# A change to a kernel

A Trainium2 kernel in raw Bass. Each change is traced through the code before it is run; then its result is given, and at the end why.

## The inputs

From the reference program:

~~~python
kernel_name = 'mk_lm_tower_d1_tok_ids512_r4_6e5a39'
~~~

The reference program's inputs, by name, type and shape:

~~~text
x: int32 [2, 1024]
mask_BS_i1_0: int32 [2, 1024]
itok_BS_0_999: int32 [2, 1024]
itok_BS_0_63: int32 [2, 1024]
mask_BS_i0_1: int32 [2, 1024]
mask_BS_b0_1: bool [2, 1024]
L0_tok_emb: float32 [128, 192]
L0_tok_Wq: float32 [2, 192, 192]
L0_tok_bq: float32 [2, 192]
L0_tok_Wk: float32 [2, 192, 192]
L0_tok_bk: float32 [2, 192]
L0_tok_Wv: float32 [2, 192, 192]
L0_tok_bv: float32 [2, 192]
L0_tok_Wo: float32 [2, 192, 192]
L0_tok_bo: float32 [2, 192]
L0_tok_W1: float32 [2, 768, 192]
L0_tok_b1: float32 [2, 768]
L0_tok_W2: float32 [2, 192, 768]
L0_tok_b2: float32 [2, 192]
L0_tok_g1: float32 [2, 192]
L0_tok_beta1: float32 [2, 192]
L0_tok_g2: float32 [2, 192]
L0_tok_beta2: float32 [2, 192]
L0_tok_gf: float32 [192]
L0_tok_betaf: float32 [192]
L0_tok_Wc: float32 [128, 192]
L0_tok_bc: float32 [128]
L0_attn_decay_logit: float32 [128]
L0_attn_W_out: float32 [128, 128]
L0_attn_b_out: float32 [128]
L0_attn_conv_w: float32 [128, 1, 5]
L0_attn_conv_b: float32 [128]
L0_attn_ln1_g: float32 [128]
L0_attn_ln1_b: float32 [128]
L0_attn_ln2_g: float32 [128]
L0_attn_ln2_b: float32 [128]
L0_attn_W1: float32 [256, 128]
L0_attn_b1: float32 [256]
L0_attn_W2: float32 [128, 256]
L0_attn_b2: float32 [128]
L0_ffn_Wg: float32 [128, 8]
L0_ffn_bg: float32 [8]
L0_ffn_W1: float32 [8, 128, 512]
L0_ffn_b1: float32 [8, 512]
L0_ffn_W2: float32 [8, 512, 128]
L0_ffn_b2: float32 [8, 128]
~~~

## The kernel

This version passes the check below. Parts that the changes do not touch are left out, as marked.

~~~python
from contextlib import ExitStack
import numpy as np
import concourse.bass as bass
from concourse import mybir
ALU = mybir.AluOpType
ACT = mybir.ActivationFunctionType
AX = mybir.AxisListType
F32 = mybir.dt.float32
BF16 = mybir.dt.bfloat16
F16 = mybir.dt.float16
F32R = mybir.dt.float32r
I32 = mybir.dt.int32
U8 = mybir.dt.uint8
P = 128
B, T = 2, 1024
NB = T // P
CH = 512
NC = T // CH
BPC = CH // P
L, D, H, FF = 2, 192, 12, 768
DH = D // H
DLO, DHI = P, D - P
DM = 128
HID = 256
KC = 5
E, EH = 8, 512
EPS = 1e-5
BAND_OUT = -1e9
KB_HI, KB_LO = -9984.0, -16.0
Q_ROWS = ((0, 16, 32), (48, 64), (80,))
K_ROWS = ((0, 48, 80), (16, 64), (32,))
NPIECE = 96
R_BIAS = 96
R_FULL = 98
R_MAX = 100
K_NAT = 100
K_ALL = 103
VW = 3 * DH + 1
HH = H // 2
LEAD = 20
PV_LAG = 4
PARTS = ((0, 0), (0, 1), (1, 0))
RING = 6
U = NB * H
def window(n):
    return [m for m in (n - 1, n, n + 1) if 0 <= m < NB]
def program(nc, x, pad, emb, wqkv, wo, w1, w2, rw, lnl, lnf, wc, ident, band, cols, decay, convw, wout, bo2,
            ln12, aw1, ab1, aw2, ab2, wg, bg, mw1, mb1, mw2, mb2, qrows, krows, out):
    with ExitStack() as ctx:
        def sb(name, shape, dt):
            return ctx.enter_context(nc.sbuf_tensor(name, shape, dt))
        work_sems = []
        def sem(name, work=True):
            s = ctx.enter_context(nc.semaphore(name))
            if work:
                work_sems.append(s)
            return s
        ps = [ctx.enter_context(nc.psum_tensor(f"bank{i}", [P, CH], F32)) for i in range(8)]
        psb = [p[:, :].bitcast(BF16) for p in ps]
        vst = sb("vst", [P, NB, H, VW], BF16)
        xa = sb("xa", [P, T], F32)
        xb = sb("xb", [P, T], F32)
        ata = sb("ata", [P, T], F32)
        atb = sb("atb", [P, T], F32)
# ... lines 65 to 79 left out
        idf = sb("idf", [P, P], F32)
# ... lines 81 to 85 left out
        ones = sb("ones", [P, P], F32)
# ... lines 87 to 93 left out
        q0s = sb("q0s", [P, H, H], BF16)
        v0b = sb("v0b", [P, H, DH], F32)
        v0t = sb("v0t", [P, 2, H, DH], F32)
        nmx = sb("nmx", [P, 3, H], F32)
        nm = sb("nm", [P, H], F32)
        nmr = sb("nmr", [P, H], F32)
        mcat = sb("mcat", [P, 3, H], BF16)
        mtr = sb("mtr", [3 * H, 2, P], BF16)
        dg0 = sb("dg0", [P, 4, H], F32)
        eg = sb("eg", [P, 4, H], F32)
        pvt = sb("pvt", [P, 2, 4, HH, DH], F32)
        den = sb("den", [P, 2, 2, HH], F32)
        att = sb("att", [P, 2, D], F32)
        fst = sb("fst", [H, 4], F32)
        f1 = sb("f1", [P, NB, H], F16)
        f2 = sb("f2", [P, NB, H], F16)
        og = sb("og", [H, 3, D], F32)
# ... lines 111 to 134 left out
        with ExitStack() as layers:
            def lsb(name, shape, dt):
                return layers.enter_context(nc.sbuf_tensor(name, shape, dt))
            stack = lsb("stack", [P, 2 * H, T], BF16)
# ... lines 139 to 150 left out
        with ExitStack() as retention:
            def rsb(name, width):
                return retention.enter_context(nc.sbuf_tensor(name, [P, width], F32))[:, :]
# ... lines 154 to 165 left out
        pfull = hid[0:H, 0:4, :].rearrange("p (i a) b -> p i (a b)", i=2)
# ... lines 167 to 181 left out
        dve_own = sem("dve_own")
# ... lines 183 to 199 left out
        v0_mm = sem("v0_mm")
        v0_ready = sem("v0_ready")
        nat_mm = sem("nat_mm")
        max_done = sem("max_done")
        sg_mm = sem("sg_mm")
        m_ready = sem("m_ready")
        mt_mm = sem("mt_mm")
        mt_copied = sem("mt_copied")
        m_in = [sem(f"m_in{i}") for i in range(2)]
        dg_ready = sem("dg_ready")
# ... lines 210 to 212 left out
        p1_ready = sem("p1_ready")
        p2_pool = sem("p2_pool")
        p2_dve = sem("p2_dve")
        pv_mm = sem("pv_mm")
        pvg_ready = sem("pvg_ready")
        comb = sem("comb")
        at_mm = sem("at_mm")
        at_copied = sem("at_copied")
        f_mm = sem("f_mm")
# ... lines 222 to 226 left out
        f2_ready = sem("f2_ready")
        og_mm = sem("og_mm")
        og_ready = sem("og_ready")
        oc_mm = sem("oc_mm")
        oc_copied = sem("oc_copied")
# ... lines 232 to 266 left out
        ROUNDS = 1 + L + 1
        class Link:
            def __init__(self, eng, own):
                self.eng, self.own, self.count = eng, own, 0
            def link(self, ins):
                self.count += 1
                ins.then_inc(self.own, 1)
                self.eng.wait_ge(self.own, self.count)
            def restart(self):
                self.count = 0
        class Stages:
            def __init__(self, eng):
                self.eng, self.count = eng, 0
            def meet(self):
                self.arrive()
                self.pass_()
            def arrive(self):
                self.count += 1
                self.eng.drain().then_inc(stage, 1)
            def pass_(self):
                self.eng.wait_ge(stage, 4 * self.count)
            def restart(self):
                self.count = 0
        def end_round(eng, r, clears=False):
            eng.drain().then_inc(arrive, 1)
            eng.wait_ge(arrive, 5 * r + 5)
            eng.sem_inc(spare, 1)
            if clears:
                eng.sem_clear(range(first, last + 1))
            eng.drain().then_inc(go, 1)
            eng.wait_ge(go, 5 * r + 5)
            eng.sem_inc(spare, 1)
        def blk(n, k=1):
            return slice(n * P, (n + k) * P)
        def half(b):
            return slice(b * HH, (b + 1) * HH)
# ... lines 303 to 305 left out
            def load_qkv(l):
                w = wqkv[bass.ds(l, 1), :, :].rearrange("o k n -> (o k) n")
                sp.dma_start(wqa[:, :], w[0:DLO, :]).then_inc(wqkv_in, 16)
                sp.dma_start(wqb[0:DHI + 1, :], w[DLO:D + 1, :]).then_inc(wqkv_in, 16)
            def load_rest(l):
                o = wo[bass.ds(l, 1), :, :].rearrange("o k n -> (o k) n")
                a = w1[bass.ds(l, 1), :, :].rearrange("o k n -> (o k) n")
                b = w2[bass.ds(l, 1), :, :].rearrange("o k n -> (o k) n")
                r = rw[bass.ds(l, 1), :, :].rearrange("o k n -> (o k) n")
                g = lnl[bass.ds(l, 1), :, :].rearrange("o k n -> (o k) n")
                for dst, src in ((woa[:, :], o[0:DLO, :]), (wob[0:DHI + 1, :], o[DLO:D + 1, :]),
                                 (w1a[:, :], a[0:DLO, :]), (w1b[0:DHI + 1, :], a[DLO:D + 1, :]),
                                 (w2s[:, :, :], b.rearrange("(j p) n -> p j n", p=P)),
                                 (rwb[0:DHI + 1, :], r[DLO:D + 1, :]),
                                 (lna[:, :], g[0:DLO, :]), (lnb[0:DHI, :], g[DLO:D, :])):
                    sp.dma_start(dst, src).then_inc(wrest_in, 16)
# ... lines 322 to 371 left out
        def _(pool):
# ... lines 373 to 386 left out
            def rstd_of(j):
                pool.wait_ge(y_stats, j + 1)
                ch.link(nc.gpsimd.tensor_tensor(ve[:, j % 4:j % 4 + 1], mv[:, j % 4, 1:2], epst[:, :], ALU.add))
                nc.gpsimd.tensor_tensor(rstd[:, j % 4:j % 4 + 1], ve[:, j % 4:j % 4 + 1], colc[:, 3:4],
                                        ALU.pow).then_inc(y_rstd, 1)
            def split_weights(e):
                nc.gpsimd.tensor_copy(w1r[:, e % 2, 0, :], mw1s[:, e, :])
                ch.link(nc.gpsimd.tensor_copy(w2r[:, e % 2, 0, :, :], mw2s[:, e, :, :]))
                nc.gpsimd.tensor_tensor(w1r[:, e % 2, 1, :], mw1s[:, e, :], w1r[:, e % 2, 0, :].bitcast(F32),
                                        ALU.subtract)
                nc.gpsimd.tensor_tensor(w2r[:, e % 2, 1, :, :], mw2s[:, e, :, :], w2r[:, e % 2, 0, :, :].bitcast(F32),
                                        ALU.subtract).then_inc(w_split, 1)
            with pool.Fori(0, B) as b:
                end_round(pool, b * ROUNDS, True)
                with pool.Fori(0, L) as l:
# ... lines 402 to 404 left out
                    for s in range(U + 18):
                        u = s - 1
                        if 0 <= u < U and u % 4 != 3:
                            pool.wait_ge(p1_ready, u + 1)
                            if u >= RING:
                                pool.wait_ge(pv_mm, u - RING + 1)
                            w = len(window(u // H)) * P
                            nc.gpsimd.tensor_tensor(p2[:, u % RING, 0:w], p32[:, u % RING, 0:w], p1[:, u % RING, 0:w],
                                                    ALU.subtract).then_inc(p2_pool, 1)
                        n, r = divmod(s, H)
                        for g, at in ((0, 0), (1, 6)):
# ... lines 416 to 457 left out
        def _(act):
# ... lines 459 to 465 left out
            def norm_out(j, k, dst, gb):
                act.wait_ge(z_mm, j + 1)
                bank = ps[4 + j % 2]
                for i, (d, (g, o)) in enumerate(zip(dst, gb)):
                    ins = nc.scalar.activation(d, bank[0:d.shape[0], i * P:(i + 1) * P], ACT.Identity, bias=o, scale=g)
                ins.then_inc(ln_out, 1)
            def norm_out_d(n):
                act.wait_ge(z_mm, NB + n + 1)
                nc.scalar.activation(xn[:, 2 + n * P:2 + (n + 1) * P], ps[4 + n % 2][:, 0:P], ACT.Identity,
                                     bias=l12[:, 1:2], scale=l12[:, 0:1]).then_inc(ln_out, 1)
            with act.Fori(0, B) as b:
# ... lines 477 to 481 left out
                with act.Fori(0, L) as l:
                    sg.restart()
                    for n in range(NB):
# ... lines 485 to 498 left out
                        nc.scalar.activation(vst[:, n, :, DH:2 * DH],
                                             resv[:, n % 2, :].rearrange("p (h d) -> p h d", d=DH),
                                             ACT.Copy).then_inc(v_p2, 1)
                    for k in range(0, 2 * H, 2):
                        act.wait_ge(tr_mm, k + 1)
                        nc.scalar.activation(stack[0:NPIECE, k, :], psb[4 + k % 4][0:NPIECE, :],
                                             ACT.Copy).then_inc(ev_act, 1)
                    sg.meet()
                    for s in range(-LEAD, U + 18):
                        if s == -LEAD + 4:
                            act.wait_ge(f_max, 1)
                            nc.scalar.activation(pfull[:, 0, 0:CH], ps[2][0:H, :], ACT.Exp, bias=fst[:, 0:1],
                                                 accum_out=fst[:, 1:2]).then_inc(f_exp, 1)
                            nc.scalar.activation(pfull[:, 0, CH:T], ps[3][0:H, :], ACT.Exp, bias=fst[:, 0:1],
                                                 accum_out=fst[:, 2:3]).then_inc(f_exp, 1)
                        if s == -LEAD + 10:
                            act.wait_ge(ft_mm, 1)
                            nc.scalar.activation(f1[:, :, :], ps[4][:, 0:NB * H].rearrange("p (n h) -> p n h", h=H),
                                                 ACT.Copy).then_inc(f1_ready, 1)
                        if s == -1:
                            act.wait_ge(oc_mm, 1)
                            nc.scalar.activation(ata[:, 0:1], ps[4][:, 0:1], ACT.Copy)
                            nc.scalar.activation(atb[0:DHI, 0:1], ps[4][0:DHI, 8:9], ACT.Copy).then_inc(oc_copied, 1)
                        for n in range(NB):
                            if s == H * n - 5:
                                act.wait_ge(mt_mm, n + 1)
                                if n >= 2:
                                    act.wait_ge(m_in[n % 2], 48 * (n // 2))
                                nc.scalar.activation(mtr[:, n % 2, :], psb[5][0:3 * H, 64:64 + P],
                                                     ACT.Copy).then_inc(mt_copied, 1)
                                act.wait_ge(dg_ready, n + 1)
                                nc.scalar.activation(eg[:, n % 4, :], dg0[:, n % 4, :], ACT.Exp).then_inc(eg_ready, 1)
                        if 0 <= s < U:
                            w = len(window(s // H)) * P
# ... lines 533 to 610 left out
        def _(dve):
# ... lines 612 to 618 left out
            def stats(j, src, wait=True):
                if wait:
                    dve.wait_ge(y_mm, j + 1)
                ch.link(nc.vector.bn_stats(stt_[:, j % 4, :], src))
                nc.vector.bn_aggr(mv[:, j % 4, :], stt_[:, j % 4, :]).then_inc(y_stats, 1)
            def normed(j, src, dst):
                dve.wait_ge(y_rstd, j + 1)
                return nc.vector.tensor_scalar(dst, src, mv[:, j % 4, 0:1], rstd[:, j % 4:j % 4 + 1],
                                               ALU.subtract, ALU.mult)
            def chunk(t, j):
                return t[:, (j % NC) * CH:(j % NC + 1) * CH]
            def heads(t):
                return t.rearrange("p (h d) -> p h d", d=DH)
            with dve.Fori(0, B) as b:
# ... lines 633 to 644 left out
                with dve.Fori(0, L) as l:
# ... lines 646 to 670 left out
                    for k in range(1, 2 * H, 2):
                        dve.wait_ge(tr_mm, k + 1)
                        nc.vector.tensor_copy(stack[0:NPIECE, k, :], psb[4 + k % 4][0:NPIECE, :]).then_inc(ev_dve, 1)
                    sg.meet()
                    nc.vector.tensor_scalar(k0s[0:K_NAT, :], stack[0:K_NAT, H:2 * H, 0], colc[0:K_NAT, 1:2], None, ALU.mult)
                    nc.vector.tensor_scalar(q0s[0:K_NAT, :, :].rearrange("p a b -> p (a b)")[:, 0:H * H:H + 1],
                                            stack[0:K_NAT, 0:H, 0], colc[0:K_NAT, 1:2], colc[0:K_NAT, 2:3],
                                            ALU.mult, ALU.add).then_inc(glob_ready, 1)
                    dve.wait_ge(v0_mm, 1)
                    for g in range(2):
                        v = ps[6 + g][:, 0:HH * VW].rearrange("p (h w) -> p h w", w=VW)
                        ch.link(nc.vector.tensor_copy(v0t[:, 0, half(g), :], v[:, :, 2 * DH:3 * DH]))
                        ch.link(nc.vector.tensor_tensor(v0t[:, 1, half(g), :], v[:, :, DH:2 * DH],
                                                        v0t[:, 0, half(g), :], ALU.add))
                        ins = nc.vector.tensor_tensor(v0b[:, half(g), :], v[:, :, 0:DH], v0t[:, 1, half(g), :], ALU.add)
                    ins.then_inc(v0_ready, 1)
                    for s in range(-LEAD, U + 18):
                        if s == -LEAD + 3:
                            dve.wait_ge(f_mm, 2)
                            nc.vector.tensor_reduce(fst[:, 2:3], ps[2][0:H, :], AX.X, ALU.max, negate=True)
                            ch.link(nc.vector.tensor_reduce(fst[:, 3:4], ps[3][0:H, :], AX.X, ALU.max, negate=True))
                            nc.vector.tensor_tensor(fst[:, 0:1], fst[:, 2:3], fst[:, 3:4], ALU.min).then_inc(f_max, 1)
                        if s == -LEAD + 7:
                            dve.wait_ge(f_exp, 2)
                            ch.link(nc.vector.tensor_tensor(fst[:, 3:4], fst[:, 1:2], fst[:, 2:3], ALU.add))
                            ch.link(nc.vector.reciprocal(fst[:, 3:4], fst[:, 3:4]))
                            nc.vector.tensor_scalar(pfull[:, 1, :], pfull[:, 0, :], fst[:, 3:4], None,
                                                    ALU.mult).then_inc(f_norm, 1)
                        if s == -LEAD + 12:
                            dve.wait_ge(f1_ready, 1)
                            nc.vector.tensor_tensor(f2[:, :, :], ps[4][:, 0:NB * H].rearrange("p (n h) -> p n h", h=H),
                                                    f1[:, :, :], ALU.subtract).then_inc(f2_ready, 1)
                        if s == -3:
                            dve.wait_ge(og_mm, 1)
                            for g in range(2):
                                v = ps[6 + g][0:H, 0:HH * VW].rearrange("p (h w) -> p h w", w=VW)
                                for i in range(3):
                                    ins = nc.vector.tensor_tensor(
                                        heads(og[:, i, :])[:, half(g), :], v[:, :, i * DH:(i + 1) * DH],
                                        heads(bm[0:H, :])[:, half(g), :], ALU.mult)
                            ins.then_inc(og_ready, 1)
                        v = s + LEAD
                        if v < U:
                            n, h = divmod(v, H)
                            w = len(window(n)) * P
                            dve.wait_ge(nat_mm, v + 1)
                            nc.vector.tensor_reduce(nmx[:, n % 3, h:h + 1], ps[v % 2][:, 0:w], AX.X, ALU.max,
                                                    negate=True).then_inc(max_done, 1)
                            if h == H - 1:
                                dve.wait_ge(max_done, v + 1)
                                dve.wait_ge(sg_mm, n + 1)
                                ch.link(nc.vector.scalar_tensor_tensor(nm[:, :], ps[5][:, 0:H], -1.0, nmx[:, n % 3, :],
                                                                       ALU.mult, ALU.min))
                                if n >= 1:
                                    dve.wait_ge(mt_mm, n)
                                ch.link(nc.vector.tensor_copy(mcat[:, 0, :], nm[:, :]))
                                ch.link(nc.vector.tensor_tensor(nmr[:, :], nm[:, :], mcat[:, 0, :], ALU.subtract))
                                ch.link(nc.vector.tensor_copy(mcat[:, 1, :], nmr[:, :]))
                                nc.vector.tensor_tensor(mcat[:, 2, :], nmr[:, :], mcat[:, 1, :], ALU.subtract)
                                nc.vector.tensor_tensor(dg0[:, n % 4, :], ps[5][:, 0:H], nm[:, :],
                                                        ALU.add).then_inc(dg_ready, 1)
                        u = s - 1
                        if 0 <= u < U and u % 4 == 3:
                            dve.wait_ge(p1_ready, u + 1)
                            if u >= RING:
                                dve.wait_ge(pv_mm, u - RING + 1)
                            w = len(window(u // H)) * P
                            nc.vector.tensor_tensor(p2[:, u % RING, 0:w], p32[:, u % RING, 0:w], p1[:, u % RING, 0:w],
                                                    ALU.subtract).then_inc(p2_dve, 1)
                        for g in range(2):
                            n, r = divmod(s - (10 if g == 0 else 16), H)
                            if r == 0 and 0 <= n < NB:
                                k = 2 * n + g
                                pv = ps[6 + g][:, 0:HH * VW].rearrange("p (h w) -> p h w", w=VW)
                                t = pvt[:, g, :, :, :]
                                dve.wait_ge(pv_mm, H * n + HH * (g + 1))
                                dve.wait_ge(pvg_ready, k + 1)
                                nc.vector.tensor_tensor(den[:, g, 0, :], pv[:, :, 3 * DH], eg[:, n % 4, half(g)], ALU.add)
                                ch.link(nc.vector.tensor_tensor(t[:, 1, :, :], pv[:, :, 2 * DH:3 * DH], t[:, 0, :, :], ALU.add))
                                nc.vector.reciprocal(den[:, g, 1, :], den[:, g, 0, :])
                                ch.link(nc.vector.tensor_tensor(t[:, 2, :, :], pv[:, :, DH:2 * DH], t[:, 1, :, :], ALU.add))
                                ch.link(nc.vector.tensor_tensor(t[:, 3, :, :], pv[:, :, 0:DH], t[:, 2, :, :], ALU.add))
                                if n >= 2 and g == 0:
                                    dve.wait_ge(at_mm, n - 1)
                                nc.vector.tensor_tensor(
                                    heads(att[:, n % 2, :])[:, half(g), :], t[:, 3, :, :],
                                    den[:, g, 1, :].unsqueeze(2).to_broadcast([P, HH, DH]), ALU.mult).then_inc(comb, 1)
# ... lines 758 to 874 left out
        def _(pe):
# ... lines 876 to 880 left out
            def ln_transpose(j, zc, width):
                pe.wait_ge(z_ready, zc + 1)
                if zc >= 2:
                    pe.wait_ge(ln_out, zc - 1)
                bank = ps[4 + zc % 2]
                ins = nc.tensor.transpose(bank[:, 0:P], zt[:, zc % 2, 0:P], idf[:, :])
                if width > P:
                    ins = nc.tensor.transpose(bank[0:width - P, P:2 * P], zt[:, zc % 2, P:width], idf[:, :])
                ins.then_inc(z_mm, 1)
            with pe.Fori(0, B) as b:
# ... lines 891 to 896 left out
                with pe.Fori(0, L) as l:
# ... lines 898 to 910 left out
                    for k in range(2 * H):
                        if k >= 4:
                            pe.wait_ge(ev_dve if k % 2 else ev_act, (k - 4) // 2 + 1)
                        for n in range(NB):
                            ins = nc.tensor.transpose(psb[4 + k % 4][0:NPIECE, blk(n)], nat[:, n, k, :], idb[:, :])
                        ins.then_inc(tr_mm, 1)
                    sg.meet()
                    for g in range(2):
                        ins = mm(ps[6 + g][:, 0:HH * VW], onesb[0:1, :], vst[0:1, 0, half(g), :], start=True, stop=True)
                    ins.then_inc(v0_mm, 1)
                    pe.wait_ge(glob_ready, 2)
                    for s in range(-LEAD, U + 18):
                        if s in (-LEAD + 1, -LEAD + 2):
                            c = s + LEAD - 1
                            for h in range(H):
                                ins = mm(ps[2 + c][0:H, :], q0s[0:K_NAT, h, :], stack[0:K_NAT, H + h, c * CH:(c + 1) * CH],
                                         start=h == 0, stop=h == H - 1)
                            ins.then_inc(f_mm, 1)
                        if s == -LEAD + 9:
                            pe.wait_ge(f_norm, 1)
                            for n in range(NB):
                                ins = nc.tensor.transpose(ps[4][:, n * H:(n + 1) * H], pfull[:, 1, blk(n)], idf[0:H, 0:H])
                            ins.then_inc(ft_mm, 1)
                        if s == -LEAD + 15:
                            pe.wait_ge(f2_ready, 1)
                            pe.wait_ge(v0_ready, 1)
                            for g in range(2):
                                for n in range(NB):
                                    for ft in (f1, f2):
                                        ins = mm(ps[6 + g][0:H, 0:HH * VW], ft[:, n, :], vst[:, n, half(g), :],
                                                 start=n == 0 and ft is f1, stop=n == NB - 1 and ft is f2)
                            ins.then_inc(og_mm, 1)
                        if s == -1:
                            pe.wait_ge(og_ready, 1)
                            for i in range(3):
                                mm(ps[4][:, 0:1], og[:, i, 0:DLO], ones[0:H, 0:1], start=i == 0, stop=i == 2)
                            for i in range(3):
                                ins = mm(ps[4][0:DHI, 8:9], og[:, i, DLO:D], ones[0:H, 0:1], start=i == 0, stop=i == 2)
                            ins.then_inc(oc_mm, 1)
                        v = s + LEAD
                        if v < U:
                            n, h = divmod(v, H)
                            win = window(n)
                            if v >= 2:
                                pe.wait_ge(max_done, v - 1)
                            s_ps = ps[v % 2]
                            q = stack[0:K_NAT, h, blk(n)]
# ... lines 958 to 964 left out
                            if h == H - 1:
# ... lines 966 to 969 left out
                                for g in range(H):
                                    ins = mm(ps[5][:, g:g + 1], stack[0:K_NAT, g, blk(n)], k0s[0:K_NAT, g:g + 1],
                                             start=True, stop=True)
                                ins.then_inc(sg_mm, 1)
                        for n in range(NB):
                            if s == H * n - 6:
                                pe.wait_ge(dg_ready, n + 1)
                                nc.tensor.transpose(psb[5][0:3 * H, 64:64 + P],
                                                    mcat[:, :, :].rearrange("p i h -> p (i h)"), idb[:, :]).then_inc(mt_mm, 1)
                            if s == H * (n + 1) + 9:
                                if n + 2 < NB:
                                    pe.wait_ge(mt_copied, n + 3)
                                elif n >= 1:
                                    pe.wait_ge(at_copied, n)
                                pe.wait_ge(comb, 2 * n + 2)
                                nc.tensor.transpose(ps[5][:, P:2 * P], att[:, n % 2, 0:DLO], idf[:, :])
                                nc.tensor.transpose(ps[5][0:DHI, 2 * P:3 * P], att[:, n % 2, DLO:D],
                                                    idf[:, :]).then_inc(at_mm, 1)
                        if 0 <= s < U:
                            n, h = divmod(s, H)
                            if h == 0:
                                pe.wait_ge(m_in[n % 2], 48 * (n // 2 + 1))
                            if s >= 3:
                                pe.wait_ge(p1_ready, s - 2)
                            elif s == 2:
                                pe.wait_ge(oc_copied, 1)
# ... lines 996 to 1004 left out
                        if 0 <= w < U:
                            n, h = divmod(w, H)
                            g, i = divmod(h, HH)
                            if i == 0 and n >= 1:
                                pe.wait_ge(comb, 2 * (n - 1) + g + 1)
                            if w % 4 == 3:
                                pe.wait_ge(p2_dve, w // 4 + 1)
                            else:
                                pe.wait_ge(p2_pool, w - w // 4 + (0 if w % 4 == 3 else 1))
                            win = window(n)
                            out_ps = ps[6 + g][:, i * VW:(i + 1) * VW]
                            for a, m in enumerate(win):
                                for pt in (p1, p2):
                                    ins = mm(out_ps, pt[:, w % RING, blk(a)], vst[:, m, h, :],
                                             start=a == 0 and pt is p1, stop=a == len(win) - 1 and pt is p2)
                            ins.then_inc(pv_mm, 1)
                    sg.meet()
                    pe.wait_ge(wrest_in, 128)
# ... lines 1023 to 1157 left out
    def y(i):
        seq.append(("y", i))
        if i >= 1:
            seq.append(("z", i - 1))
# ... lines 1162 to 1179 left out
SEQ_C = _seq_c()
def _units():
    order = [u for k in range(NB + 1) for u in ([("h", k)] if k < NB else []) + ([("x", k - 1)] if k else [])]
    return ([NB + order.index((kind, n)) for n in range(NB)] for kind in "hx")
UNIT_H, UNIT_X = _units()
_OUTS = [((2, 1024, 128), 'float32')]
def kernel(**inputs):
# ... lines 1187 to 1194 left out
    def cat(ws, bs):
        w = _np.concatenate([_np.transpose(g[t + n], (0, 2, 1)) for n in ws], axis=2)
        r = _np.concatenate([g[t + n][:, None, :] for n in bs], axis=2)
        return _np.concatenate([w, r], axis=1)
    def row(v):
        return v.reshape(1, -1)
    def columns(*vs):
        return _np.stack(vs, axis=-1)
# ... lines 1203 to 1233 left out
    for name, v in arrays.items():
        v = _np.ascontiguousarray(v)
        held[f"in_{name}"] = v
        args.append(nc.dram_tensor(f"in_{name}", v.shape, _mybir.dt.from_np(v.dtype), kind="ExternalInput").ap())
    for i, (shape, dtype) in enumerate(_OUTS):
        args.append(nc.dram_tensor(f"out_{i}", shape, _mybir.dt.from_np(_np.dtype(dtype)), kind="ExternalOutput").ap())
# ... lines 1240 to 1243 left out
~~~

## The check

Each version is built for the chip and then run in the instruction-level simulator with its race detector on. The run must end, and the outputs must be finite and agree with the reference within bounds. A version can fail by a data race, a semaphore race, a deadlock, NaN or inf, wrong values, a read of memory that it has not written, or a refusal by the build. The simulator fills memory that was never written with NaN and refuses most reads of bytes that still belong to an earlier tile.

## Change 1, to the kernel above

~~~diff
--- before.py
+++ after.py
@@ -40,6 +40,8 @@
 LEAD = 20
 PV_LAG = 4
 PARTS = ((0, 0), (0, 1), (1, 0))
+SHARE = 6
+ROW = 78
 RING = 6
 U = NB * H
 def window(n):
@@ -272,6 +274,10 @@
                 self.count += 1
                 ins.then_inc(self.own, 1)
                 self.eng.wait_ge(self.own, self.count)
+            def mark(self, ins):
+                self.count += 1
+                ins.then_inc(self.own, 1)
+                return self.count
             def restart(self):
                 self.count = 0
         class Stages:
@@ -404,7 +410,7 @@
                     sg.meet()
                     for s in range(U + 18):
                         u = s - 1
-                        if 0 <= u < U and u % 4 != 3:
+                        if 0 <= u < U and u % SHARE != SHARE - 1:
                             pool.wait_ge(p1_ready, u + 1)
                             if u >= RING:
                                 pool.wait_ge(pv_mm, u - RING + 1)
@@ -505,22 +511,22 @@
                                              ACT.Copy).then_inc(ev_act, 1)
                     sg.meet()
                     for s in range(-LEAD, U + 18):
-                        if s == -LEAD + 4:
+                        if s == ROW + 13:
                             act.wait_ge(f_max, 1)
-                            nc.scalar.activation(pfull[:, 0, 0:CH], ps[2][0:H, :], ACT.Exp, bias=fst[:, 0:1],
+                            nc.scalar.activation(pfull[:, 0, 0:CH], ps[0][0:H, :], ACT.Exp, bias=fst[:, 0:1],
                                                  accum_out=fst[:, 1:2]).then_inc(f_exp, 1)
-                            nc.scalar.activation(pfull[:, 0, CH:T], ps[3][0:H, :], ACT.Exp, bias=fst[:, 0:1],
+                            nc.scalar.activation(pfull[:, 0, CH:T], ps[1][0:H, :], ACT.Exp, bias=fst[:, 0:1],
                                                  accum_out=fst[:, 2:3]).then_inc(f_exp, 1)
-                        if s == -LEAD + 10:
+                        if s == ROW + 17:
                             act.wait_ge(ft_mm, 1)
-                            nc.scalar.activation(f1[:, :, :], ps[4][:, 0:NB * H].rearrange("p (n h) -> p n h", h=H),
+                            nc.scalar.activation(f1[:, :, :], ps[0][:, 0:NB * H].rearrange("p (n h) -> p n h", h=H),
                                                  ACT.Copy).then_inc(f1_ready, 1)
-                        if s == -1:
+                        if s == U + 17:
                             act.wait_ge(oc_mm, 1)
-                            nc.scalar.activation(ata[:, 0:1], ps[4][:, 0:1], ACT.Copy)
-                            nc.scalar.activation(atb[0:DHI, 0:1], ps[4][0:DHI, 8:9], ACT.Copy).then_inc(oc_copied, 1)
+                            nc.scalar.activation(ata[:, 0:1], ps[2][:, 0:1], ACT.Copy)
+                            nc.scalar.activation(atb[0:DHI, 0:1], ps[2][0:DHI, 8:9], ACT.Copy).then_inc(oc_copied, 1)
                         for n in range(NB):
-                            if s == H * n - 5:
+                            if s == H * n - 4:
                                 act.wait_ge(mt_mm, n + 1)
                                 if n >= 2:
                                     act.wait_ge(m_in[n % 2], 48 * (n // 2))
@@ -676,85 +682,104 @@
                     nc.vector.tensor_scalar(q0s[0:K_NAT, :, :].rearrange("p a b -> p (a b)")[:, 0:H * H:H + 1],
                                             stack[0:K_NAT, 0:H, 0], colc[0:K_NAT, 1:2], colc[0:K_NAT, 2:3],
                                             ALU.mult, ALU.add).then_inc(glob_ready, 1)
-                    dve.wait_ge(v0_mm, 1)
-                    for g in range(2):
-                        v = ps[6 + g][:, 0:HH * VW].rearrange("p (h w) -> p h w", w=VW)
-                        ch.link(nc.vector.tensor_copy(v0t[:, 0, half(g), :], v[:, :, 2 * DH:3 * DH]))
-                        ch.link(nc.vector.tensor_tensor(v0t[:, 1, half(g), :], v[:, :, DH:2 * DH],
-                                                        v0t[:, 0, half(g), :], ALU.add))
-                        ins = nc.vector.tensor_tensor(v0b[:, half(g), :], v[:, :, 0:DH], v0t[:, 1, half(g), :], ALU.add)
-                    ins.then_inc(v0_ready, 1)
                     for s in range(-LEAD, U + 18):
-                        if s == -LEAD + 3:
-                            dve.wait_ge(f_mm, 2)
-                            nc.vector.tensor_reduce(fst[:, 2:3], ps[2][0:H, :], AX.X, ALU.max, negate=True)
-                            ch.link(nc.vector.tensor_reduce(fst[:, 3:4], ps[3][0:H, :], AX.X, ALU.max, negate=True))
+                        v, u = s + LEAD, s - 1
+                        if s == -LEAD + 2:
+                            dve.wait_ge(v0_mm, 1)
+                            for g in range(2):
+                                pv = ps[6 + g][:, 0:HH * VW].rearrange("p (h w) -> p h w", w=VW)
+                                ch.link(nc.vector.tensor_copy(v0t[:, 0, half(g), :], pv[:, :, 2 * DH:3 * DH]))
+                                ch.link(nc.vector.tensor_tensor(v0t[:, 1, half(g), :], pv[:, :, DH:2 * DH],
+                                                                v0t[:, 0, half(g), :], ALU.add))
+                                ins = nc.vector.tensor_tensor(v0b[:, half(g), :], pv[:, :, 0:DH], v0t[:, 1, half(g), :],
+                                                              ALU.add)
+                            ins.then_inc(v0_ready, 1)
+                        if s == ROW + 12:
+                            dve.wait_ge(f_mm, 1)
+                            nc.vector.tensor_reduce(fst[:, 2:3], ps[0][0:H, :], AX.X, ALU.max, negate=True)
+                            ch.link(nc.vector.tensor_reduce(fst[:, 3:4], ps[1][0:H, :], AX.X, ALU.max, negate=True))
                             nc.vector.tensor_tensor(fst[:, 0:1], fst[:, 2:3], fst[:, 3:4], ALU.min).then_inc(f_max, 1)
-                        if s == -LEAD + 7:
+                        if s == ROW + 15:
                             dve.wait_ge(f_exp, 2)
                             ch.link(nc.vector.tensor_tensor(fst[:, 3:4], fst[:, 1:2], fst[:, 2:3], ALU.add))
                             ch.link(nc.vector.reciprocal(fst[:, 3:4], fst[:, 3:4]))
                             nc.vector.tensor_scalar(pfull[:, 1, :], pfull[:, 0, :], fst[:, 3:4], None,
                                                     ALU.mult).then_inc(f_norm, 1)
-                        if s == -LEAD + 12:
+                        if s == ROW + 18:
                             dve.wait_ge(f1_ready, 1)
-                            nc.vector.tensor_tensor(f2[:, :, :], ps[4][:, 0:NB * H].rearrange("p (n h) -> p n h", h=H),
+                            nc.vector.tensor_tensor(f2[:, :, :], ps[0][:, 0:NB * H].rearrange("p (n h) -> p n h", h=H),
                                                     f1[:, :, :], ALU.subtract).then_inc(f2_ready, 1)
-                        if s == -3:
+                        if s == U + 14:
                             dve.wait_ge(og_mm, 1)
                             for g in range(2):
-                                v = ps[6 + g][0:H, 0:HH * VW].rearrange("p (h w) -> p h w", w=VW)
+                                v_ = ps[1 - g][0:H, 0:HH * VW].rearrange("p (h w) -> p h w", w=VW)
                                 for i in range(3):
                                     ins = nc.vector.tensor_tensor(
-                                        heads(og[:, i, :])[:, half(g), :], v[:, :, i * DH:(i + 1) * DH],
+                                        heads(og[:, i, :])[:, half(g), :], v_[:, :, i * DH:(i + 1) * DH],
                                         heads(bm[0:H, :])[:, half(g), :], ALU.mult)
                             ins.then_inc(og_ready, 1)
-                        v = s + LEAD
+                        n, r = divmod(s + 8, H)
+                        maximum = n < NB and r <= 2
+                        if maximum and r == 0:
+                            dve.wait_ge(max_done, H * n + H)
+                            dve.wait_ge(sg_mm, n + 1)
+                            m_link = ch.mark(nc.vector.scalar_tensor_tensor(nm[:, :], ps[5][:, 0:H], -1.0, nmx[:, n % 3, :],
+                                                                            ALU.mult, ALU.min))
+                        if maximum and r == 1:
+                            dve.wait_ge(dve_own, m_link)
+                            m_link = ch.mark(nc.vector.tensor_tensor(nmr[:, :], nm[:, :], mcat[:, 0, :], ALU.subtract))
+                        if maximum and r == 2:
+                            dve.wait_ge(dve_own, m_link)
+                            nc.vector.tensor_tensor(mcat[:, 2, :], nmr[:, :], mcat[:, 1, :], ALU.subtract)
+                        cn, cr = divmod(s - 10, H)
+                        g, cr = divmod(cr, 6)
+                        combine = 0 <= cn < NB and cr <= 2
+                        pv = ps[6 + g][:, 0:HH * VW].rearrange("p (h w) -> p h w", w=VW)
+                        t = pvt[:, g, :, :, :]
+                        if combine and cr == 0:
+                            dve.wait_ge(pv_mm, H * cn + HH * (g + 1))
+                            dve.wait_ge(pvg_ready, 2 * cn + g + 1)
+                            nc.vector.tensor_tensor(den[:, g, 0, :], pv[:, :, 3 * DH], eg[:, cn % 4, half(g)], ALU.add)
+                            c_link = ch.mark(nc.vector.tensor_tensor(t[:, 1, :, :], pv[:, :, 2 * DH:3 * DH], t[:, 0, :, :],
+                                                                     ALU.add))
+                        if combine and cr == 1:
+                            dve.wait_ge(dve_own, c_link)
+                            nc.vector.reciprocal(den[:, g, 1, :], den[:, g, 0, :])
+                            c_link = ch.mark(nc.vector.tensor_tensor(t[:, 2, :, :], pv[:, :, DH:2 * DH], t[:, 1, :, :],
+                                                                     ALU.add))
+                        if combine and cr == 2:
+                            dve.wait_ge(dve_own, c_link)
+                            c_link = ch.mark(nc.vector.tensor_tensor(t[:, 3, :, :], pv[:, :, 0:DH], t[:, 2, :, :], ALU.add))
                         if v < U:
-                            n, h = divmod(v, H)
-                            w = len(window(n)) * P
+                            vn, h = divmod(v, H)
+                            w = len(window(vn)) * P
                             dve.wait_ge(nat_mm, v + 1)
-                            nc.vector.tensor_reduce(nmx[:, n % 3, h:h + 1], ps[v % 2][:, 0:w], AX.X, ALU.max,
+                            nc.vector.tensor_reduce(nmx[:, vn % 3, h:h + 1], ps[v % 2][:, 0:w], AX.X, ALU.max,
                                                     negate=True).then_inc(max_done, 1)
-                            if h == H - 1:
-                                dve.wait_ge(max_done, v + 1)
-                                dve.wait_ge(sg_mm, n + 1)
-                                ch.link(nc.vector.scalar_tensor_tensor(nm[:, :], ps[5][:, 0:H], -1.0, nmx[:, n % 3, :],
-                                                                       ALU.mult, ALU.min))
-                                if n >= 1:
-                                    dve.wait_ge(mt_mm, n)
-                                ch.link(nc.vector.tensor_copy(mcat[:, 0, :], nm[:, :]))
-                                ch.link(nc.vector.tensor_tensor(nmr[:, :], nm[:, :], mcat[:, 0, :], ALU.subtract))
-                                ch.link(nc.vector.tensor_copy(mcat[:, 1, :], nmr[:, :]))
-                                nc.vector.tensor_tensor(mcat[:, 2, :], nmr[:, :], mcat[:, 1, :], ALU.subtract)
-                                nc.vector.tensor_tensor(dg0[:, n % 4, :], ps[5][:, 0:H], nm[:, :],
-                                                        ALU.add).then_inc(dg_ready, 1)
-                        u = s - 1
-                        if 0 <= u < U and u % 4 == 3:
+                        if 0 <= u < U and u % SHARE == SHARE - 1:
                             dve.wait_ge(p1_ready, u + 1)
                             if u >= RING:
                                 dve.wait_ge(pv_mm, u - RING + 1)
                             w = len(window(u // H)) * P
                             nc.vector.tensor_tensor(p2[:, u % RING, 0:w], p32[:, u % RING, 0:w], p1[:, u % RING, 0:w],
                                                     ALU.subtract).then_inc(p2_dve, 1)
-                        for g in range(2):
-                            n, r = divmod(s - (10 if g == 0 else 16), H)
-                            if r == 0 and 0 <= n < NB:
-                                k = 2 * n + g
-                                pv = ps[6 + g][:, 0:HH * VW].rearrange("p (h w) -> p h w", w=VW)
-                                t = pvt[:, g, :, :, :]
-                                dve.wait_ge(pv_mm, H * n + HH * (g + 1))
-                                dve.wait_ge(pvg_ready, k + 1)
-                                nc.vector.tensor_tensor(den[:, g, 0, :], pv[:, :, 3 * DH], eg[:, n % 4, half(g)], ALU.add)
-                                ch.link(nc.vector.tensor_tensor(t[:, 1, :, :], pv[:, :, 2 * DH:3 * DH], t[:, 0, :, :], ALU.add))
-                                nc.vector.reciprocal(den[:, g, 1, :], den[:, g, 0, :])
-                                ch.link(nc.vector.tensor_tensor(t[:, 2, :, :], pv[:, :, DH:2 * DH], t[:, 1, :, :], ALU.add))
-                                ch.link(nc.vector.tensor_tensor(t[:, 3, :, :], pv[:, :, 0:DH], t[:, 2, :, :], ALU.add))
-                                if n >= 2 and g == 0:
-                                    dve.wait_ge(at_mm, n - 1)
-                                nc.vector.tensor_tensor(
-                                    heads(att[:, n % 2, :])[:, half(g), :], t[:, 3, :, :],
-                                    den[:, g, 1, :].unsqueeze(2).to_broadcast([P, HH, DH]), ALU.mult).then_inc(comb, 1)
+                        if maximum and r == 0:
+                            if n >= 1:
+                                dve.wait_ge(mt_mm, n)
+                            dve.wait_ge(dve_own, m_link)
+                            m_link = ch.mark(nc.vector.tensor_copy(mcat[:, 0, :], nm[:, :]))
+                        if maximum and r == 1:
+                            dve.wait_ge(dve_own, m_link)
+                            m_link = ch.mark(nc.vector.tensor_copy(mcat[:, 1, :], nmr[:, :]))
+                        if maximum and r == 2:
+                            nc.vector.tensor_tensor(dg0[:, n % 4, :], ps[5][:, 0:H], nm[:, :], ALU.add).then_inc(dg_ready, 1)
+                        if combine and cr == 2:
+                            dve.wait_ge(dve_own, c_link)
+                            if cn >= 2 and g == 0:
+                                dve.wait_ge(at_mm, cn - 1)
+                            nc.vector.tensor_tensor(
+                                heads(att[:, cn % 2, :])[:, half(g), :], t[:, 3, :, :],
+                                den[:, g, 1, :].unsqueeze(2).to_broadcast([P, HH, DH]), ALU.mult).then_inc(comb, 1)
                     sg.meet()
                     pend = []
                     for kind, i in SEQ_C:
@@ -920,32 +945,37 @@
                     ins.then_inc(v0_mm, 1)
                     pe.wait_ge(glob_ready, 2)
                     for s in range(-LEAD, U + 18):
-                        if s in (-LEAD + 1, -LEAD + 2):
-                            c = s + LEAD - 1
-                            for h in range(H):
-                                ins = mm(ps[2 + c][0:H, :], q0s[0:K_NAT, h, :], stack[0:K_NAT, H + h, c * CH:(c + 1) * CH],
+                        if ROW <= s < ROW + H:
+                            h = s - ROW
+                            if h == 0:
+                                pe.wait_ge(max_done, U)
+                            for c in range(NC):
+                                ins = mm(ps[c][0:H, :], q0s[0:K_NAT, h, :], stack[0:K_NAT, H + h, c * CH:(c + 1) * CH],
                                          start=h == 0, stop=h == H - 1)
-                            ins.then_inc(f_mm, 1)
-                        if s == -LEAD + 9:
+                            if h == H - 1:
+                                ins.then_inc(f_mm, 1)
+                        if s == ROW + 16:
                             pe.wait_ge(f_norm, 1)
                             for n in range(NB):
-                                ins = nc.tensor.transpose(ps[4][:, n * H:(n + 1) * H], pfull[:, 1, blk(n)], idf[0:H, 0:H])
+                                ins = nc.tensor.transpose(ps[0][:, n * H:(n + 1) * H], pfull[:, 1, blk(n)], idf[0:H, 0:H])
                             ins.then_inc(ft_mm, 1)
-                        if s == -LEAD + 15:
-                            pe.wait_ge(f2_ready, 1)
-                            pe.wait_ge(v0_ready, 1)
+                        if ROW + 19 <= s < ROW + 19 + NB:
+                            n = s - ROW - 19
+                            if n == 0:
+                                pe.wait_ge(f2_ready, 1)
                             for g in range(2):
-                                for n in range(NB):
-                                    for ft in (f1, f2):
-                                        ins = mm(ps[6 + g][0:H, 0:HH * VW], ft[:, n, :], vst[:, n, half(g), :],
-                                                 start=n == 0 and ft is f1, stop=n == NB - 1 and ft is f2)
-                            ins.then_inc(og_mm, 1)
-                        if s == -1:
+                                for ft in (f1, f2):
+                                    ins = mm(ps[1 - g][0:H, 0:HH * VW], ft[:, n, :], vst[:, n, half(g), :],
+                                             start=n == 0 and ft is f1, stop=n == NB - 1 and ft is f2)
+                            if n == NB - 1:
+                                ins.then_inc(og_mm, 1)
+                        if s == U + 16:
                             pe.wait_ge(og_ready, 1)
+                            pe.wait_ge(p1_ready, U)
                             for i in range(3):
-                                mm(ps[4][:, 0:1], og[:, i, 0:DLO], ones[0:H, 0:1], start=i == 0, stop=i == 2)
+                                mm(ps[2][:, 0:1], og[:, i, 0:DLO], ones[0:H, 0:1], start=i == 0, stop=i == 2)
                             for i in range(3):
-                                ins = mm(ps[4][0:DHI, 8:9], og[:, i, DLO:D], ones[0:H, 0:1], start=i == 0, stop=i == 2)
+                                ins = mm(ps[2][0:DHI, 8:9], og[:, i, DLO:D], ones[0:H, 0:1], start=i == 0, stop=i == 2)
                             ins.then_inc(oc_mm, 1)
                         v = s + LEAD
                         if v < U:
@@ -972,7 +1002,7 @@
                                              start=True, stop=True)
                                 ins.then_inc(sg_mm, 1)
                         for n in range(NB):
-                            if s == H * n - 6:
+                            if s == H * n - 5:
                                 pe.wait_ge(dg_ready, n + 1)
                                 nc.tensor.transpose(psb[5][0:3 * H, 64:64 + P],
                                                     mcat[:, :, :].rearrange("p i h -> p (i h)"), idb[:, :]).then_inc(mt_mm, 1)
@@ -991,8 +1021,6 @@
                                 pe.wait_ge(m_in[n % 2], 48 * (n // 2 + 1))
                             if s >= 3:
                                 pe.wait_ge(p1_ready, s - 2)
-                            elif s == 2:
-                                pe.wait_ge(oc_copied, 1)
                             win = window(n)
                             for i, m in enumerate(win):
                                 ins = mm(ps[2 + s % 3][:, blk(i)], stack[0:K_ALL, H + h, blk(m)],
@@ -1005,12 +1033,14 @@
                         if 0 <= w < U:
                             n, h = divmod(w, H)
                             g, i = divmod(h, HH)
+                            if w == 0:
+                                pe.wait_ge(v0_ready, 1)
                             if i == 0 and n >= 1:
                                 pe.wait_ge(comb, 2 * (n - 1) + g + 1)
-                            if w % 4 == 3:
-                                pe.wait_ge(p2_dve, w // 4 + 1)
+                            if w % SHARE == SHARE - 1:
+                                pe.wait_ge(p2_dve, w // SHARE + 1)
                             else:
-                                pe.wait_ge(p2_pool, w - w // 4 + (0 if w % 4 == 3 else 1))
+                                pe.wait_ge(p2_pool, w + 1 - w // SHARE)
                             win = window(n)
                             out_ps = ps[6 + g][:, i * VW:(i + 1) * VW]
                             for a, m in enumerate(win):
~~~

### Trace

1. Hunks in order.
- Constants `SHARE = 6`, `ROW = 78`.
- `Link.mark`: increments `own`, returns the count, no wait.
- Pool: `p2` split by `u % SHARE`.
- ACT: exp and `f1` move to `ROW + 13` and `ROW + 17`, on banks 0 and 1; the `oc` copies move to `U + 17` on bank 2; the `mtr` copy moves to `H * n - 4`.
- DVE: `v0t`/`v0b` move to s = -18; the `fst`, `f2` and `og` work moves late; the block maximum (`nm`, `mcat`, `nmr`, `dg0`) is spread over three trips; the combine is spread over three trips.
- PE: `f_mm` is spread over s = 78..89 on banks 0 and 1; `ft_mm`, `og_mm` and `oc_mm` move; the `mcat` transpose moves to `H * n - 5`; the `oc_copied` wait goes; `v0_ready` is awaited at w = 0; the `p2` counts change.

2. `p2` counts. DVE takes u = 5, 11, ..., 95, which is 16 units, and Pool takes 80. At w = 4, PE awaits `p2_pool` 5 - 0 = 5 (units 0..4). At w = 6 it awaits 7 - 1 = 6 (0..4 and 6). At w = 94 it awaits 95 - 15 = 80. For DVE, w = 5 needs 1 and w = 95 needs 16. Slot reuse still waits `pv_mm` u - 5. The counts agree.

3. Can `mark` lose an ordering? `dve_own` rises only on DVE and each mark returns its own number. The maximum and the combine share the counter but hold separate `m_link` and `c_link`. At s = 16 (s + 8 = 24, n = 2, r = 0; s - 10 = 6, cn = 0, g = 1, cr = 0) both run: the maximum marks k, the combine k + 1, and the `mcat[:, 0, :]` copy waits k and marks k + 2. The next trip waits k + 2 and then k + 1. Each wait covers its producer.

4. Combine range. `cn, cr = divmod(s - 10, H)` with `0 <= cn < NB`. At s = -20 the argument is -30, so cn = -3 and `combine` is false. At s = 10, cn = 0 and DVE waits `pv_mm` 6; PE issues w = 5 at s = 9. The last is cn = 7, g = 1, cr = 2 at s = 102, below 114. `comb` reaches 16. Before the product, `c_link` covers `t[:, 3]`, whose mark follows the reciprocal of the trip before.

5. Maximum range, run from the first trip. The lines are `n, r = divmod(s + 8, H)` and `maximum = n < NB and r <= 2`. At s = -8 the pair is (0, 0), as intended: v = 11 was reduced at s = -9. But the loop starts at s = -LEAD = -20, where s + 8 = -12 and `divmod(-12, 12)` is (-1, 0). Is n = -1 excluded? The test has no lower bound, and -1 < 8 holds, so `maximum` is true at s = -20, -19 and -18.

6. Following s = -20, n = -1, r = 0. `dve.wait_ge(max_done, H * n + H)` asks for 0 and `dve.wait_ge(sg_mm, n + 1)` asks for 0; both hold at once. Then `scalar_tensor_tensor(nm, ps[5][:, 0:H], -1.0, nmx[:, n % 3, :], ...)` reads slot -1 % 3 = 2. The shown writer of `nmx` is the reduce `nmx[:, vn % 3, h:h + 1]`. In this trip it comes later in program order and goes to slot 0; slot 2 is first written at vn = 2, v = 24, s = 4. In the first layer of the first batch the read therefore takes all twelve columns of slot 2 before any shown write. `nmx` is its own `sb` tensor, so no other name supplies the bytes. Bank 5 at that moment holds what the piece transposes left on partitions 0..95, with `sg_mm` results not yet there.

7. Same phantom block, r = 1 and r = 2. At s = -20 `mcat[:, 0, :]` is copied from `nm`; at s = -19 `nmr` and `mcat[:, 1, :]` follow; at s = -18 `mcat[:, 2, :]`, and then `dg0[:, n % 4, :]` goes to slot 3 with `.then_inc(dg_ready, 1)`. `dg_ready` gets nine increments per layer where the waits count eight.

8. Does the extra increment open a race? PE at s = -5 awaits `dg_ready` 1, which the phantom met at s = -18. Its other order with DVE is `max_done`: v = 15 waits 14, the increment of v = 13 at DVE s = -7. After that increment DVE still issues the `mcat[:, 1, :]` copy at s = -7, `mcat[:, 2, :]` at s = -6, and the `dg0` read of bank 5. Nothing orders those with the transpose that reads `mcat` and writes `psb[5]`. So there is also a race on `mcat` and a possible bank 5 collision; the Trainium skill's PSUM page calls a TensorE write beside a VectorE read of one bank and quadrant an error. ACT's `eg` for block n has the same weak wait, so it can read `dg0` before its write. All this lies later than step 6.

9. Does the phantom block hang anything? Its waits are 0 or already marked values, and `if n >= 1` skips `mt_mm`. The extra increment only loosens waits. No stall comes from it.

10. Global row. At s = 78 PE awaits `max_done` 96, so banks 0 and 1 are free of the last reduces (s = 75). One `f_mm` increment sits on the last matmul (h = 11, c = 1); the skill's TensorE page states that matmuls complete in program order, so it covers both banks. DVE reads at s = 90, ACT at s = 91, DVE `f_norm` at s = 93, PE transposes into bank 0 at s = 94 behind `f_norm`, `f1` at s = 95, `f2` at s = 96, `og` from s = 97 behind `f2_ready`. The `og` groups use bank 1 for g = 0 and bank 0 for g = 1, each with its own start, and DVE's `ps[1 - g]` matches. This chain closes.

11. `oc`. At s = 112 PE awaits `og_ready` and `p1_ready` 96, so readers of bank 2 for the scores are done; ACT copies at s = 113, the last trip. The two groups in bank 2 run one after the other, and the first is complete before the second's start clears bits. This closes too.

12. `v0`. Banks 6 and 7 are read at DVE s = -18; PE awaits `v0_ready` 1 at w = 0 before writing bank 6, and bank 7 follows in PE order. The removed s = 2 wait guarded bank 4, which the row work no longer uses. New operands stay on DVE, ACT or PE with fp32 PSUM reads, which is legal.

13. Weighing. The first fault met is the VectorE read of `nmx[:, 2, :]` at s = -20 of the first layer: it is certain on every schedule, because both its waits ask for 0, and the simulator holds NaN there. The premature `dg_ready` races come about a dozen trips later. The forecast is a failure on never-written memory; a report worded as NaN, or the race on `mcat` or bank 5, are the nearest alternatives.

Verdict before the run: it reads memory that it has not written, or goes out of bounds (chance of passing: 3 in 100).

### Result

The version read memory that it had not written, or went out of bounds.

~~~text
RuntimeError: Attempt to read data for psum tensor bank5 (id: 6) accessed memory that's partially uninitialized
~~~

## Trying a fix

Step 5 found the fault: `maximum` admits n = -1. The message's bank5 is the `ps[5][:, 0:H]` operand of step 6, written so far only on partitions 0..95; it was refused before step 13's `nmx` could be reported. The repair is the missing lower bound.

~~~diff
--- before.py
+++ after.py
@@ -720,5 +720,5 @@
                             ins.then_inc(og_ready, 1)
                         n, r = divmod(s + 8, H)
-                        maximum = n < NB and r <= 2
+                        maximum = 0 <= n < NB and r <= 2
                         if maximum and r == 0:
                             dve.wait_ge(max_done, H * n + H)
~~~

With the bound, the first maximum runs at s = -8, after `sg_mm` 1 has filled all partitions of bank 5, and `dg_ready` rises eight times per layer, which also removes step 8's races. No count or space is added. The remaining risk is the late global row: `pfull` lies in `hid`, and left-out lines may use `hid`, or depend on the old timing. The printed waits otherwise close without a cycle. Chance of passing: 85 in 100.

The patched version passed the check.

The run confirms that the lower bound clears every reported fault; the patched version was not run on a chip. It is a cure: the phantom block disappears, and with it the early `dg_ready` increment. It gives up no part of the change. "written so far only on partitions 0..95" and the link from the message to this one read rest partly on left-out lines. The run shows no harm from the late global row.

## Why change 1 failed

The deciding rule is the check's own: no read of memory that was never written. A wait for a count of 0 orders nothing, so neither semaphore could hold the phantom block back.

Before the change, the maximum stood under `if v < U:` and `if h == H - 1:`, with `v = s + LEAD` starting at 0. Its first run thus waited for `sg_mm` 1, after matmuls that write the columns it reads on all 128 partitions.

A chip could still be harmed by the unpatched version: the extra `dg_ready` increment lets PE transpose `mcat` into bank 5 while DVE may still write `mcat` or read that bank, and the Trainium skill's PSUM page makes a TensorE write that meets a VectorE read in one bank and quadrant a collision. That effect was not run.

The trace in hindsight. Step 5 decided it, and step 6 found the right instruction and noted what the transposes left in bank 5.

Step 13 is false in "The first fault met is the VectorE read of `nmx[:, 2, :]`": the message names bank5, most likely the other input of that same instruction. The unwritten `nmx` slot is real too, but was not reported.

Step 4's "PE issues w = 5 at s = 9" and step 11's freeing of bank 2 through `p1_ready` rest partly on left-out lines. The patched version supports steps 10 to 12 in the simulator only.

To carry over. When straight-line work keyed to a block's last unit is rescheduled by `divmod` over a loop that starts at a negative index, evaluate the guard at the first trip and check both bounds. For each phantom trip, check which bytes of every operand have been written and which semaphores it raises.
